# Tanh RNN with residual, then shared and routed mixture-of-experts feed-forward

A Trainium2 kernel in raw Bass, and a series of changes to it. Each change is traced through the code, then its result is given.

The sequence is cut into `NB` blocks of 128 steps; PE, ScalarE and VectorE run the recurrence one step at a time in `pe_step`, `act_step` and `dve_step`, with the input term seeded by ScalarE into column 2 of `z` in the PSUM banks `zb`. Weights and activations are split into high and low float16 parts, and the first block's steps also carry that splitting for the feed-forward weights. While block i runs its recurrence, the feed-forward of block i-1 is interleaved: two shared halves and the experts, with up products in `ub`, gates in `et` and `gt`, hidden values in `hid` and down products in `db`. VectorE accumulates each unit into `acc`, which ScalarE first fills with the residual rows and SP stores once per block. Named semaphores such as `h_hi`, `z_ready`, `hid_ready`, `added` and `seeded` order the five instruction streams.

## The inputs

The reference program's inputs, by name, type and shape:

~~~text
x: float32 [2, 2048, 512]
cond_1024: float32 [2, 512]
L0_cond_Wx: float32 [512, 512]
L0_cond_Wh: float32 [512, 512]
L0_cond_b: float32 [512]
L1_cond_router_W: float32 [1024, 8]
L1_cond_router_bias: float32 [8]
L1_cond_w1: float32 [512, 1024]
L1_cond_w3: float32 [512, 1024]
L1_cond_w2: float32 [1024, 512]
L1_cond_W1e: float32 [8, 512, 512]
L1_cond_W2e: float32 [8, 512, 512]
~~~

## The kernel

This version passes the check below.

~~~python
import math
import concourse.bass as bass
from concourse import mybir
from contextlib import ExitStack
def rnn_then_moe_kernel(
    nc: bass.Bass,
    x: bass.AP,
    cond: bass.AP,
    Wx: bass.AP,
    Wh: bass.AP,
    b_rnn: bass.AP,
    router_W: bass.AP,
    router_bias: bass.AP,
    w1: bass.AP,
    w3: bass.AP,
    w2: bass.AP,
    W1e: bass.AP,
    W2e: bass.AP,
    out: bass.AP,
):
    f32 = mybir.dt.float32
    f16 = mybir.dt.float16
    ALU = mybir.AluOpType
    ACT = mybir.ActivationFunctionType
    AX = mybir.AxisListType
    ds = bass.ds
    P = 128
    B, T, C = x.shape
    E, _, HE = W1e.shape
    HS = w1.shape[1]
    TB = P
    NB = T // TB
    KC = C // P
    N = B * TB
    HALVES = HS // HE
    JC = HE // P
    UNITS = HALVES + E
    CH = UNITS * JC
    PART = KC * C
    WS = 64.0
    GS = 2.0 * WS
    OS = 1.0 / (3.0 * GS * WS)
    HSTEPS = 16
    ESTEPS = (TB - HALVES * HSTEPS) // E
    UP_H = 12
    UP_E = ESTEPS // 2
    SL = 4
    NSH = 3 * HALVES
    NEX = 2 * E
    BIG = 1.0e30
    sc13 = nc.dram_tensor("shared_up_parts", [HALVES * JC, P, 2, 2, KC, P], f16).ap()
    sc2 = nc.dram_tensor("shared_down_parts", [HALVES, P, 2 * PART], f16).ap()
    ctx = ExitStack()
    with ctx:
        def sb(name, shape, dt):
            return ctx.enter_context(nc.sbuf_tensor(name, shape, dt))
        def sem(name):
            return ctx.enter_context(nc.semaphore(name))
        wx = sb("wx", [P, 2 * PART], f16)
        wh = sb("wh", [P, 2 * PART], f16)
        we1 = sb("we1", [P, E * 2 * PART], f16)
        we2 = sb("we2", [P, E * 2 * PART], f16)
        stream = sb("stream", [P, 2 * PART], f32)
        s13 = stream[:, 0:PART].bitcast(f16).rearrange("p (s w q k c) -> p s w q k c", s=2, w=2, q=2, k=KC)
        s2 = stream[:, PART:2 * PART].bitcast(f16)
        stage = stream[:, :].rearrange("p (s n) -> p s n", s=2)
        hp = sb("hp", [P, KC, 2, B, 1], f16)
        hist = sb("hist", [P, KC, B, TB], f32)
        xw = sb("xw", [P, KC, B, TB + 2], f32)
        pre = sb("pre", [P, KC, B, 1], f32)
        xn = sb("xn", [P, B, C], f32)
        xt = sb("xt", [P, KC, N], f32)
        xp = sb("xp", [P, 2, KC, N], f16)
        x1 = sb("x1", [P, KC, N], f32)
        x1p = sb("x1p", [P, 2, KC, N], f16)
        et = sb("et", [P, 2, N], f32)
        ut = sb("ut", [P, N], f32)
        gt = sb("gt", [P, 2, N], f32)
        hid = sb("hid", [P, JC, 2, N], f16)
        acc = sb("acc", [P, B, C], f32)
        ident = sb("ident", [P, P], f32)
        ones = sb("ones", [1, P], f32)
        ct = sb("ct", [P, KC, B, 1], f32)
        b64 = sb("b64", [P, KC], f32)
        rw = sb("rw", [P, 2 * KC, E], f32)
        rb = sb("rb", [P, B, E], f32)
        rev = sb("rev", [P, B, E], f32)
        trow = sb("trow", [1, B * E], f32)
        base = sb("base", [P, B * E], f32)
        nlog = sb("nlog", [P, B * E], f32)
        pw = sb("pw", [P, B * E], f32)
        sg = sb("sg", [P, B, E], f32)
        sel = sb("sel", [P, B, E], f32)
        m1 = sb("m1", [P, B, E], f32)
        oh1 = sb("oh1", [P, B, E], f32)
        oh2 = sb("oh2", [P, B, E], f32)
        mx = sb("mx", [P, B, 1], f32)
        den = sb("den", [P, B, 1], f32)
        okd = sb("okd", [P, B, 1], f32)
        alt = sb("alt", [P, B, 1], f32)
        gates = sb("gates", [P, B * E], f32)
        def bank(name):
            return ctx.enter_context(nc.psum_tensor(name, [P, 512], f32))
        zb = [bank(f"zb{i}") for i in range(2)]
        ub = [bank(f"ub{i}") for i in range(4)]
        db = [bank(f"db{i}") for i in range(2)]
        rbk = ub[3]
        z = [zb[i][:, 0:KC * 3 * B].rearrange("p (j c b) -> p j c b", j=KC, c=3) for i in range(2)]
        small_in = sem("small_in")
        x_in = sem("x_in")
        wxh_in = sem("wxh_in")
        staged = [sem("staged0"), sem("staged1")]
        s13_in = [sem("s13_in0"), sem("s13_in1")]
        s2_in = sem("s2_in")
        scratch_out = sem("scratch_out")
        acc_free = sem("acc_free")
        consts = sem("consts")
        ident0 = sem("ident0")
        b_scaled = sem("b_scaled")
        h0_hi = sem("h0_hi")
        t_ps = sem("t_ps")
        t_row = sem("t_row")
        w_hi = sem("w_hi")
        w_split = sem("w_split")
        z_ready = sem("z_ready")
        seeded = sem("seeded")
        pre_ready = sem("pre_ready")
        h_kept = sem("h_kept")
        h_hi = sem("h_hi")
        h_ready = sem("h_ready")
        xt_ps = sem("xt_ps")
        xt_ready = sem("xt_ready")
        xp_hi = sem("xp_hi")
        xp_ready = sem("xp_ready")
        xw_ps = sem("xw_ps")
        xw_ready = sem("xw_ready")
        x1_ready = sem("x1_ready")
        x1_hi = sem("x1_hi")
        x1p_ready = sem("x1p_ready")
        x1_rows = sem("x1_rows")
        acc_set = sem("acc_set")
        logits = sem("logits")
        nlog_ready = sem("nlog_ready")
        pow_ready = sem("pow_ready")
        chain = sem("chain")
        up_done = sem("up_done")
        act_done = sem("act_done")
        u_done = sem("u_done")
        g_done = sem("g_done")
        hid_hi = sem("hid_hi")
        hid_ready = sem("hid_ready")
        down_done = sem("down_done")
        added = sem("added")
        block = ctx.enter_context(nc.Block())
        def chunk_no(m, w, j):
            return m * CH + w * JC + j
        def unit_no(m, w):
            return m * UNITS + w
        XW_BANK = [2, 0, 1, 3]
        def to_scratch(sp, g):
            sp.wait_ge(w_split, 2 + SL * (g + 1))
            src = we2[:, (2 + g) * 2 * PART:(3 + g) * 2 * PART]
            if g < 2 * HALVES:
                w, h = g // HALVES, g % HALVES
                parts = src.rearrange("p (g n) -> p g n", n=C)
                for j in range(JC):
                    sp.dma_start(sc13[h * JC + j, :, w, :, :, :].rearrange("p q k c -> p (q k) c"),
                                 parts[:, :, j * P:(j + 1) * P]).then_inc(scratch_out, 16)
            else:
                sp.dma_start(sc2[g - 2 * HALVES, :, :], src).then_inc(scratch_out, 16)
        def x_block(sp, i):
            sp.wait_ge(xt_ps, i * 2)
            sp.dma_start(xn[:, :, :], x[:, ds(i * TB, TB), :].rearrange("b t c -> t b c")).then_inc(x_in, 16)
        def half_weights(sp, m, h, first=False):
            for j in range(JC):
                if j == 2 and h == 0 and not first:
                    block_out(sp, m - 1)
                if not (first and j < 2):
                    before = chunk_no(m, h, j - 2) if (h > 0 or j >= 2) else chunk_no(m - 1, HALVES - 1, JC - 2 + j)
                    sp.wait_ge(up_done, before + 1)
                sp.dma_start(s13[:, j % 2, :, :, :, :].rearrange("p w q k c -> p (w q k c)"),
                             sc13[h * JC + j, :, :, :, :, :].rearrange("p w q k c -> p (w q k c)"))\
                  .then_inc(s13_in[j % 2], 16)
            if not first:
                before = unit_no(m, h - 1) if h > 0 else unit_no(m - 1, HALVES - 1)
                sp.wait_ge(down_done, (before + 1) * B)
            sp.dma_start(s2, sc2[h, :, :]).then_inc(s2_in, 16)
        def block_out(sp, m):
            sp.wait_ge(added, (m + 1) * (UNITS * B) + 1)
            sp.dma_start(out[:, ds(m * TB, TB), :].rearrange("b t c -> t b c"), acc[:, :, :]).then_inc(acc_free, 16)
        @block.sync
        def _(sp):
            sp.dma_start(stage[:, 0, :].rearrange("p (k n) -> p k n", k=KC),
                         Wx.rearrange("(k p) n -> p k n", p=P)).then_inc(wxh_in, 16)
            sp.dma_start(stage[:, 1, :].rearrange("p (k n) -> p k n", k=KC),
                         Wh.rearrange("(k p) n -> p k n", p=P)).then_inc(wxh_in, 16)
            with nc.allow_non_contiguous_dma(reason="a few KB of constants, once"):
                sp.dma_start(b64[:, :], b_rnn.rearrange("(k p) -> p k", p=P)).then_inc(small_in, 16)
                sp.dma_start(acc[:, 0, 0:KC], b_rnn.rearrange("(k p) -> p k", p=P)).then_inc(acc_free, 16)
                for b in range(B):
                    sp.dma_start(ct[:, :, b, 0], cond[b, :].rearrange("(k p) -> p k", p=P)).then_inc(small_in, 16)
                sp.dma_start(rw[:, :, :], router_W.rearrange("(k p) e -> p k e", p=P)).then_inc(small_in, 16)
                for b in range(B):
                    sp.dma_start(rb[:, b, :], router_bias.rearrange("(o e) -> o e", o=1).to_broadcast([P, E]))\
                      .then_inc(small_in, 16)
            def k_rows(w, r0, c0):
                return w[r0:r0 + C, c0:c0 + C].rearrange("(k p) n -> p k n", p=P)
            shared = [k_rows(w, 0, h * HE) for w in (w1, w3) for h in range(HALVES)]
            shared += [k_rows(w2, h * HE, 0) for h in range(HALVES)]
            for g in range(NSH):
                sp.wait_ge(w_split, 2 + (SL * (g - 2) + SL if g >= 2 else 0))
                sp.dma_start(stage[:, g % 2, :].rearrange("p (k n) -> p k n", k=KC), shared[g])\
                  .then_inc(staged[g % 2], 16)
                if g >= 1:
                    to_scratch(sp, g - 1)
            for s, w in enumerate((W1e, W2e)):
                sp.wait_ge(w_split, 2 + SL * (NSH - 1 + s))
                if s == 1:
                    to_scratch(sp, NSH - 1)
                sp.dma_start(stage[:, s, :].rearrange("p (k n) -> p k n", k=KC),
                             w[0, :, :].rearrange("(k p) n -> p k n", p=P)).then_inc(staged[s], 16)
            with sp.Fori(1, E) as e:
                for s, w in enumerate((W1e, W2e)):
                    sp.wait_ge(w_split, e * (2 * SL) + (2 + SL * (NSH - 1 + s)))
                    sp.dma_start(stage[:, s, :].rearrange("p (k n) -> p k n", k=KC),
                                 w.rearrange("e r n -> (e r) n")[ds(e * C, C), :]
                                 .rearrange("(k p) n -> p k n", p=P)).then_inc(staged[s], 16)
            sp.wait_ge(w_split, 2 + SL * (NSH + NEX))
            sp.wait_ge(scratch_out, 16 * (2 * HALVES * JC + HALVES))
            half_weights(sp, 0, 0, first=True)
            half_weights(sp, 0, 1)
            with sp.Fori(1, NB) as i:
                half_weights(sp, i, 0)
                half_weights(sp, i, 1)
            block_out(sp, NB - 1)
            sp.wait_ge(acc_free, 16 * (NB + 1))
        def pool_pow(pool, m):
            pool.wait_ge(nlog_ready, m + 1)
            nc.gpsimd.tensor_tensor(pw[:, :], base[:, :], nlog[:, :], ALU.pow).then_inc(pow_ready, 1)
        @block.gpsimd
        def _(pool):
            nc.gpsimd.memset(ones[:, :], 1.0).then_inc(consts, 1)
            nc.gpsimd.memset(xw[:, :, :, TB:TB + 2], 0.0).then_inc(consts, 1)
            nc.gpsimd.memset(base[:, :], math.e).then_inc(consts, 1)
            for e in range(E):
                nc.gpsimd.memset(rev[:, :, e], float(E - e)).then_inc(consts, 1)
            nc.gpsimd.memset(ident[:, :], 0.0).then_inc(ident0, 1)
            pool.wait_ge(ident0, 1)
            nc.gpsimd.affine_select(out=ident[:, :], in_=ident[:, :], compare_op=ALU.not_equal, fill=1.0, base=0,
                                    pattern=[[-1, P]], channel_multiplier=1).then_inc(consts, 1)
            x_block(pool, 0)
            with pool.Fori(1, NB) as i:
                x_block(pool, i)
                pool_pow(pool, i - 1)
            pool_pow(pool, NB - 1)
        def wpart(w, q, k, c0, n):
            return w[:, q * PART + k * C + c0:q * PART + k * C + c0 + n]
        THREE = ((0, 0), (0, 1), (1, 0))
        def pe_step(pe, n, par):
            pe.wait_ge(h_hi, n + 1)
            for j in range(KC):
                for k in range(KC):
                    nc.tensor.matmul(z[par][:, j, 0, :], wpart(wh, 1, k, j * P, P), hp[:, k, 0, :, 0],
                                     start=(j == 0 and k == 0), stop=False, skip_group_check=True)
            pe.wait_ge(h_ready, n + 1)
            for j in range(KC):
                for k in range(KC):
                    last = nc.tensor.matmul(z[par][:, j, 0:2, :], wpart(wh, 0, k, j * P, P), hp[:, k, :, :, 0],
                                            start=False, stop=(k == KC - 1), skip_group_check=True)
            last.then_inc(z_ready, 1)
        def pe_inputs(pe, i):
            pe.wait_ge(x_in, (i + 1) * 16)
            for k in range(KC):
                for b in range(B):
                    o = (k % 2) * N + b * TB
                    last = nc.tensor.transpose(ub[k // 2][:, o:o + TB], xn[:, b, k * P:(k + 1) * P], ident[:, :])
                if k % 2 == 1:
                    last.then_inc(xt_ps, 1)
        def pe_xw(pe, i):
            pe.wait_ge(xp_ready, i + 1)
            for j in range(KC):
                if XW_BANK[j] < 2:
                    pe.wait_ge(xt_ready, (i + 1) * 2)
                if XW_BANK[j] == 3:
                    pe.wait_ge(nlog_ready, i)
                for k in range(KC):
                    for q, r in THREE:
                        last = nc.tensor.matmul(ub[XW_BANK[j]][:, 0:N], wpart(wx, q, k, j * P, P), xp[:, r, k, :],
                                                start=(k == 0 and q + r == 0), stop=(k == KC - 1 and q == 1))
                last.then_inc(xw_ps, 1)
        def pe_rows(pe, m):
            pe.wait_ge(x1_ready, m + 1)
            pe.wait_ge(added, m * (UNITS * B) + 1)
            for b in range(B):
                for k in range(KC):
                    last = nc.tensor.transpose(db[b][:, k * P:(k + 1) * P], x1[:, k, b * TB:(b + 1) * TB],
                                               ident[:, :])
                last.then_inc(x1_rows, 1)
            for b in range(B):
                o = rbk[:, b * E:(b + 1) * E]
                for k in range(KC):
                    nc.tensor.matmul(o, x1[:, k, b * TB:(b + 1) * TB], rw[:, k, :], start=(k == 0), stop=False)
                last = nc.tensor.matmul(o, ones[0:1, :], trow[0:1, b * E:(b + 1) * E], start=False, stop=True)
            last.then_inc(logits, 1)
        def half_ups(pe, m, h, todo):
            per = KC * len(THREE)
            for n in todo:
                j, r = divmod(n, 2 * per)
                w, r = divmod(r, per)
                k, t = divmod(r, len(THREE))
                if w == 0 and r == 0:
                    pe.wait_ge(s13_in[j % 2], (m * (HALVES * JC // 2) + (h * JC + j) // 2 + 1) * 16)
                    if j >= 2:
                        pe.wait_ge(hid_ready, chunk_no(m, h, j - 2) + 1)
                q, s = THREE[t]
                mm = nc.tensor.matmul(ub[2 * (j % 2) + w][:, 0:N], s13[:, j % 2, w, q, k, :], x1p[:, s, k, :],
                                      start=(r == 0), stop=(r == per - 1))
                if w == 1 and r == per - 1:
                    mm.then_inc(up_done, 1)
        def expert_ups(pe, e, todo):
            per = KC * len(THREE)
            for n in todo:
                j, r = divmod(n, per)
                k, t = divmod(r, len(THREE))
                q, s = THREE[t]
                mm = nc.tensor.matmul(ub[j][:, 0:N], we1[:, ds(e * (2 * PART) + (q * PART + k * C + j * P), P)],
                                      x1p[:, s, k, :], start=(r == 0), stop=(r == per - 1))
                if r == per - 1:
                    mm.then_inc(up_done, 1)
        def downs(pe, m, w, weights, order, todo, first_unit=False):
            for n in todo:
                b, k = order[n // len(THREE)]
                q, s = THREE[n % len(THREE)]
                first, lastk = k == 0 and n % len(THREE) == 0, k == JC - 1 and n % len(THREE) == 2
                if first:
                    if first_unit:
                        pe.wait_ge(acc_set, m * B + (b + 1))
                    else:
                        pe.wait_ge(added, unit_no(m, w) * B + (b + 2 - B))
                if n % len(THREE) == 0:
                    pe.wait_ge(hid_ready, chunk_no(m, w, k) + 1)
                mm = nc.tensor.matmul(db[b][:, :], hid[:, k, s, b * TB:(b + 1) * TB], weights(q, k),
                                      start=first, stop=lastk)
                if lastk:
                    mm.then_inc(down_done, 1)
        H_ORDER = [(b, k) for b in range(B) for k in range(JC - 1)] + [(b, JC - 1) for b in range(B)]
        E_ORDER = [(b, k) for b in range(B) for k in range(JC)]
        DOWNS = B * JC * len(THREE)
        def pe_half(pe, m, h, step0, rnn=True):
            ups = 2 * JC * KC * len(THREE)
            for s in range(HSTEPS):
                if rnn:
                    pe_step(pe, step0 + s, s % 2)
                if s < UP_H:
                    half_ups(pe, m, h, range(s * ups // UP_H, (s + 1) * ups // UP_H))
                else:
                    r = HSTEPS - UP_H
                    if s == UP_H:
                        pe.wait_ge(s2_in, (m * HALVES + h + 1) * 16)
                    downs(pe, m, h, lambda q, k: s2[:, q * PART + k * C:q * PART + (k + 1) * C], H_ORDER,
                          range((s - UP_H) * DOWNS // r, (s - UP_H + 1) * DOWNS // r), first_unit=(h == 0))
        def pe_expert(pe, m, e, step0, rnn=True):
            ups = JC * KC * len(THREE)
            for s in range(ESTEPS):
                if rnn:
                    pe_step(pe, step0 + s, s % 2)
                if s < UP_E:
                    expert_ups(pe, e, range(s * ups // UP_E, (s + 1) * ups // UP_E))
                else:
                    r = ESTEPS - UP_E
                    downs(pe, m, e + HALVES,
                          lambda q, k: we2[:, ds(e * (2 * PART) + (q * PART + k * C), C)], E_ORDER,
                          range((s - UP_E) * DOWNS // r, (s - UP_E + 1) * DOWNS // r))
        @block.tensor
        def _(pe):
            pe.wait_ge(consts, E + 4)
            pe.wait_ge(small_in, 16 * (4 + B))
            for b in range(B):
                for k in range(KC):
                    last = nc.tensor.matmul(rbk[0:1, b * E:(b + 1) * E], ct[:, k, b, :], rw[:, KC + k, :],
                                            start=(k == 0), stop=(k == KC - 1))
            last.then_inc(t_ps, 1)
            pe.wait_ge(t_row, 1)
            pe_inputs(pe, 0)
            pe.wait_ge(w_split, 1)
            pe_xw(pe, 0)
            pe.wait_ge(w_split, 2)
            pe.wait_ge(seeded, 2)
            with pe.Fori(0, TB // SL) as g:
                for s in range(SL):
                    pe_step(pe, g * SL + s, s % 2)
            with pe.Fori(1, NB) as i:
                pe_inputs(pe, i)
                pe_rows(pe, i - 1)
                pe_xw(pe, i)
                pe.wait_ge(seeded, i * (TB + 2) + 2)
                pe.wait_ge(x1p_ready, i)
                for h in range(HALVES):
                    pe_half(pe, i - 1, h, i * TB + h * HSTEPS)
                with pe.Fori(0, E) as e:
                    pe_expert(pe, i - 1, e, i * TB + e * ESTEPS + HALVES * HSTEPS)
            pe_rows(pe, NB - 1)
            pe.wait_ge(nlog_ready, NB)
            pe.wait_ge(x1p_ready, NB)
            for h in range(HALVES):
                pe_half(pe, NB - 1, h, 0, rnn=False)
            with pe.Fori(0, E) as e:
                pe_expert(pe, NB - 1, e, 0, rnn=False)
        def act_step(act, n, t, par):
            act.wait_ge(pre_ready, n + 1)
            nc.scalar.activation(hp[:, :, 0, :, :], pre[:, :, :, :], ACT.Tanh, scale=1.0 / WS).then_inc(h_hi, 1)
            nc.scalar.activation(hist[:, :, :, ds(t, 1)], pre[:, :, :, :], ACT.Tanh, scale=1.0 / WS)\
              .then_inc(h_kept, 1)
            act_seed(t + 2, par)
        def act_seed(t, par):
            nc.scalar.activation(z[par][:, :, 2, :], xw[:, :, :, ds(t, 1)].rearrange("p j b o -> p j (b o)"),
                                 ACT.Copy).then_inc(seeded, 1)
        def act_inputs(act, i):
            for c in range(2):
                act.wait_ge(xt_ps, i * 2 + (c + 1))
                nc.scalar.activation(xt[:, 2 * c:2 * c + 2, :].rearrange("p k n -> p (k n)"), ub[c][:, :], ACT.Copy)\
                  .then_inc(xt_ready, 1)
            act.wait_ge(xt_ready, (i + 1) * 2)
            nc.scalar.activation(xp[:, 0, :, :], xt[:, :, :], ACT.Copy).then_inc(xp_hi, 1)
        def act_xw(act, i):
            for j in range(KC):
                act.wait_ge(xw_ps, i * KC + (j + 1))
                nc.scalar.activation(xw[:, j, :, 0:TB], ub[XW_BANK[j]][:, 0:N].rearrange("p (b t) -> p b t", b=B),
                                     ACT.Identity, bias=b64[:, j:j + 1]).then_inc(xw_ready, 1)
            act.wait_ge(xw_ready, (i + 1) * KC)
            for t in range(2):
                act_seed(t, t)
        def act_rows(act, m):
            act.wait_ge(x1_ready, m + 1)
            nc.scalar.activation(x1p[:, 0, :, :], x1[:, :, :], ACT.Copy).then_inc(x1_hi, 1)
            act.wait_ge(acc_free, (m + 1) * 16)
            for b in range(B):
                act.wait_ge(x1_rows, m * B + (b + 1))
                nc.scalar.activation(acc[:, b, :], db[b][:, :], ACT.Copy).then_inc(acc_set, 1)
            act.wait_ge(logits, m + 1)
            nc.scalar.activation(nlog[:, :], rbk[:, 0:B * E], ACT.Copy, scale=-1.0).then_inc(nlog_ready, 1)
        def act_gate(act, m, w, j, bank_no, func, scale):
            act.wait_ge(up_done, chunk_no(m, w, j) + 1)
            nc.scalar.activation(et[:, j % 2, :], ub[bank_no][:, 0:N], func, scale=scale).then_inc(act_done, 1)
        def act_hi(act, m, w, j, g, scale, done):
            act.wait_ge(done, (m * (HALVES * JC) + w * JC + j if done is g_done else chunk_no(m, w, j)) + 1)
            nc.scalar.activation(hid[:, j, 0, :], g[:, j % 2, :], ACT.Copy, scale=scale).then_inc(hid_hi, 1)
        H_GATE = {3 * (j + 1): j for j in range(JC)}
        E_GATE = {2: 0, 3: 1, 5: 2, 6: 3}
        def act_half(act, m, h, step0, t0, rnn=True):
            for s in range(HSTEPS):
                if rnn:
                    act_step(act, step0 + s, t0 + s, s % 2)
                if s in H_GATE:
                    act_gate(act, m, h, H_GATE[s], 2 * (H_GATE[s] % 2), ACT.Tanh, 0.5 / WS)
                if s - 1 in H_GATE:
                    act_hi(act, m, h, H_GATE[s - 1], gt, 1.0, g_done)
        def act_expert(act, m, e, step0, t0, rnn=True):
            for s in range(ESTEPS):
                if rnn:
                    act_step(act, step0 + s, t0 + s, s % 2)
                if s - 1 in E_GATE:
                    act_hi(act, m, e + HALVES, E_GATE[s - 1], et, GS, act_done)
                if s in E_GATE:
                    if E_GATE[s] >= 2:
                        act.wait_ge(hid_ready, chunk_no(m, e + HALVES, E_GATE[s] - 2) + 1)
                    act_gate(act, m, e + HALVES, E_GATE[s], E_GATE[s], ACT.Gelu, 1.0 / WS)
        def split_hi(act, dst, src):
            nc.scalar.activation(dst, src, ACT.Copy, scale=WS).then_inc(w_hi, 1)
        @block.scalar
        def _(act):
            n = PART // SL
            act.wait_ge(consts, E + 4)
            act.wait_ge(small_in, 16 * (4 + B))
            nc.scalar.activation(hp[:, :, 0, :, :], ct[:, :, :, :], ACT.Gelu).then_inc(h0_hi, 1)
            act.wait_ge(h0_hi, 1)
            nc.scalar.activation(hp[:, :, 0, :, :], ct[:, :, :, :], ACT.Copy).then_inc(h_hi, 1)
            act.wait_ge(t_ps, 1)
            nc.scalar.activation(trow[0:1, :], rbk[0:1, 0:B * E], ACT.Copy).then_inc(t_row, 1)
            act_inputs(act, 0)
            for g, w in enumerate((wx, wh)):
                act.wait_ge(wxh_in, 16 * 2)
                nc.scalar.activation(w[:, 0:PART], stage[:, g, :], ACT.Copy, scale=WS).then_inc(w_hi, 1)
            act.wait_ge(b_scaled, 1)
            act_xw(act, 0)
            for g in range(NSH):
                act.wait_ge(staged[g % 2], 16 * (g // 2 + 1))
                for s in range(SL):
                    act_step(act, g * SL + s, g * SL + s, s % 2)
                    o = (2 + g) * 2 * PART + s * n
                    split_hi(act, we2[:, o:o + n], stage[:, g % 2, s * n:(s + 1) * n])
            with act.Fori(0, E) as e:
                for c, w in enumerate((we1, we2)):
                    act.wait_ge(staged[c], e * 16 + 16 * (NSH // 2 + 1))
                    for s in range(SL):
                        t = e * (2 * SL) + (NSH * SL + c * SL + s)
                        act_step(act, t, t, s % 2)
                        if c == 1 and s == 0:
                            act.wait_ge(scratch_out, 16 * (2 * HALVES * JC + HALVES))
                        split_hi(act, w[:, ds(e * (2 * PART) + s * n, n)], stage[:, c, s * n:(s + 1) * n])
            with act.Fori((NSH + NEX), TB // SL) as g:
                for s in range(SL):
                    act_step(act, g * SL + s, g * SL + s, s % 2)
            with act.Fori(1, NB) as i:
                act.wait_ge(x1_ready, i)
                act_inputs(act, i)
                act_rows(act, i - 1)
                act_xw(act, i)
                for h in range(HALVES):
                    act_half(act, i - 1, h, i * TB + h * HSTEPS, h * HSTEPS)
                with act.Fori(0, E) as e:
                    act_expert(act, i - 1, e, i * TB + e * ESTEPS + HALVES * HSTEPS,
                               e * ESTEPS + HALVES * HSTEPS)
            act_rows(act, NB - 1)
            for h in range(HALVES):
                act_half(act, NB - 1, h, 0, 0, rnn=False)
            with act.Fori(0, E) as e:
                act_expert(act, NB - 1, e, 0, 0, rnn=False)
        def dve_step(dve, n, t, par):
            dve.wait_ge(z_ready, n + 1)
            nc.vector.tensor_reduce(pre[:, :, :, 0], z[par].rearrange("p j c b -> p j b c"), axis=AX.X, op=ALU.add)\
              .then_inc(pre_ready, 1)
            dve.wait_ge(h_hi, n + 2)
            dve.wait_ge(h_kept, n + 1)
            nc.vector.tensor_tensor(hp[:, :, 1, :, :], hist[:, :, :, ds(t, 1)], hp[:, :, 0, :, :], ALU.subtract)\
              .then_inc(h_ready, 1)
        def dve_inputs(dve, i):
            dve.wait_ge(xp_hi, i + 1)
            nc.vector.tensor_tensor(xp[:, 1, :, :], xt[:, :, :], xp[:, 0, :, :], ALU.subtract).then_inc(xp_ready, 1)
        CHAIN = 26
        def dve_gates(dve, m):
            count = [0]
            def link(ins):
                count[0] += 1
                ins.then_inc(chain, 1)
                dve.wait_ge(chain, m * CHAIN + count[0])
            def pick(onehot):
                link(nc.vector.tensor_reduce(mx[:, :, 0], sel[:, :, :], axis=AX.X, op=ALU.max))
                link(nc.vector.tensor_tensor(m1[:, :, :], sel[:, :, :], mx[:, :, :].to_broadcast([P, B, E]),
                                             ALU.is_ge))
                link(nc.vector.tensor_tensor(m1[:, :, :], m1[:, :, :], rev[:, :, :], ALU.mult))
                link(nc.vector.tensor_reduce(mx[:, :, 0], m1[:, :, :], axis=AX.X, op=ALU.max))
                link(nc.vector.tensor_tensor(onehot[:, :, :], m1[:, :, :], mx[:, :, :].to_broadcast([P, B, E]),
                                             ALU.is_equal))
            dve.wait_ge(pow_ready, m + 1)
            link(nc.vector.tensor_scalar(pw[:, :], pw[:, :], 1.0, None, ALU.add))
            link(nc.vector.reciprocal(sg[:, :, :].rearrange("p b e -> p (b e)"), pw[:, :]))
            link(nc.vector.tensor_tensor(sel[:, :, :], sg[:, :, :], rb[:, :, :], ALU.add))
            pick(oh1)
            link(nc.vector.scalar_tensor_tensor(out=sel[:, :, :], in0=oh1[:, :, :], scalar=-BIG, in1=sel[:, :, :],
                                                op0=ALU.mult, op1=ALU.add))
            pick(oh2)
            link(nc.vector.tensor_tensor(m1[:, :, :], oh1[:, :, :], oh2[:, :, :], ALU.add))
            link(nc.vector.tensor_tensor(oh1[:, :, :], m1[:, :, :], sg[:, :, :], ALU.mult))
            link(nc.vector.tensor_reduce(den[:, :, 0], oh1[:, :, :], axis=AX.X, op=ALU.add))
            link(nc.vector.tensor_scalar(okd[:, :, :], den[:, :, :], 1e-9, OS, ALU.is_gt, ALU.mult))
            link(nc.vector.tensor_scalar(alt[:, :, :], okd[:, :, :], -0.5, 0.5 * OS, ALU.mult, ALU.add))
            link(nc.vector.tensor_scalar(den[:, :, :], den[:, :, :], 1e-9, None, ALU.add))
            link(nc.vector.reciprocal(den[:, :, :], den[:, :, :]))
            link(nc.vector.tensor_tensor(den[:, :, :], den[:, :, :], okd[:, :, :], ALU.mult))
            for b in range(B):
                link(nc.vector.tensor_scalar(oh2[:, b, :], m1[:, b, :], alt[:, b, :], None, ALU.mult))
            for b in range(B):
                link(nc.vector.scalar_tensor_tensor(out=gates[:, b * E:(b + 1) * E], in0=oh1[:, b, :],
                                                    scalar=den[:, b, :], in1=oh2[:, b, :],
                                                    op0=ALU.mult, op1=ALU.add))
            assert count[0] == CHAIN
        def dve_x1(dve, m):
            dve.wait_ge(h_kept, (m + 1) * TB)
            nc.vector.tensor_tensor(x1[:, :, :], xt[:, :, :], hist[:, :, :, :].rearrange("p k b t -> p k (b t)"),
                                    ALU.add).then_inc(x1_ready, 1)
        def dve_rows(dve, m):
            dve.wait_ge(x1_hi, m + 1)
            nc.vector.tensor_tensor(x1p[:, 1, :, :], x1[:, :, :], x1p[:, 0, :, :], ALU.subtract)\
              .then_inc(x1p_ready, 1)
            dve_gates(dve, m)
        def dve_silu(dve, m, h, j):
            a, b = ub[2 * (j % 2)][:, 0:N], ub[2 * (j % 2) + 1][:, 0:N]
            dve.wait_ge(act_done, chunk_no(m, h, j) + 1)
            nc.vector.scalar_tensor_tensor(out=ut[:, :], in0=et[:, j % 2, :], scalar=1.0, in1=a,
                                           op0=ALU.add, op1=ALU.mult).then_inc(u_done, 1)
            dve.wait_ge(u_done, m * (HALVES * JC) + (h * JC + j + 1))
            nc.vector.scalar_tensor_tensor(out=gt[:, j % 2, :], in0=ut[:, :], scalar=GS / (2.0 * WS * WS), in1=b,
                                           op0=ALU.mult, op1=ALU.mult).then_inc(g_done, 1)
        def dve_lo(dve, m, w, j, g, scale):
            dve.wait_ge(hid_hi, chunk_no(m, w, j) + 1)
            nc.vector.scalar_tensor_tensor(out=hid[:, j, 1, :], in0=g[:, j % 2, :], scalar=scale,
                                           in1=hid[:, j, 0, :], op0=ALU.mult, op1=ALU.subtract)\
               .then_inc(hid_ready, 1)
        def dve_add(dve, m, w, b, scalar):
            dve.wait_ge(down_done, unit_no(m, w) * B + (b + 1))
            nc.vector.scalar_tensor_tensor(out=acc[:, b, :], in0=db[b][:, :], scalar=scalar, in1=acc[:, b, :],
                                           op0=ALU.mult, op1=ALU.add).then_inc(added, 1)
        def dve_half(dve, m, h, step0, t0, rnn=True):
            for s in range(HSTEPS):
                if rnn:
                    dve_step(dve, step0 + s, t0 + s, s % 2)
                if s in H_GATE:
                    dve_silu(dve, m, h, H_GATE[s])
                if s - 1 in H_GATE:
                    dve_lo(dve, m, h, H_GATE[s - 1], gt, 1.0)
                if s == HSTEPS - 1:
                    for b in range(B):
                        dve.wait_ge(added, unit_no(m, h) * B + (b + 1))
                        dve_add(dve, m, h, b, OS)
        def dve_expert(dve, m, e, step0, t0, rnn=True):
            for s in range(ESTEPS):
                if rnn:
                    dve_step(dve, step0 + s, t0 + s, s % 2)
                if s - 1 in E_GATE:
                    dve_lo(dve, m, e + HALVES, E_GATE[s - 1], et, GS)
                for b, at in ((0, UP_E + 3), (1, ESTEPS - 1)):
                    if s == at:
                        dve.wait_ge(added, unit_no(m, e + HALVES) * B + (b + 1))
                        dve_add(dve, m, e + HALVES, b, gates[:, ds(e + b * E, 1)])
        def split_lo(dve, count, dst, hi, src):
            dve.wait_ge(w_hi, count)
            nc.vector.scalar_tensor_tensor(out=dst, in0=src, scalar=WS, in1=hi, op0=ALU.mult, op1=ALU.subtract)\
              .then_inc(w_split, 1)
        @block.vector
        def _(dve):
            n = PART // SL
            dve.wait_ge(consts, E + 4)
            dve.wait_ge(small_in, 16 * (4 + B))
            nc.vector.tensor_scalar(b64[:, :], b64[:, :], WS, None, ALU.mult).then_inc(b_scaled, 1)
            nc.vector.memset(gates[:, :], 0.0).then_inc(added, 1)
            dve.wait_ge(h_hi, 1)
            nc.vector.tensor_tensor(hp[:, :, 1, :, :], ct[:, :, :, :], hp[:, :, 0, :, :], ALU.subtract)\
              .then_inc(h_ready, 1)
            dve_inputs(dve, 0)
            for g, w in enumerate((wx, wh)):
                split_lo(dve, g + 1, w[:, PART:2 * PART], w[:, 0:PART], stage[:, g, :])
            dve.wait_ge(xw_ready, KC)
            for g in range(NSH):
                for s in range(SL):
                    dve_step(dve, g * SL + s, g * SL + s, s % 2)
                    o = (2 + g) * 2 * PART + s * n
                    split_lo(dve, 2 + g * SL + s + 1, we2[:, PART + o:PART + o + n], we2[:, o:o + n],
                             stage[:, g % 2, s * n:(s + 1) * n])
            with dve.Fori(0, E) as e:
                for c, w in enumerate((we1, we2)):
                    for s in range(SL):
                        t = e * (2 * SL) + (NSH * SL + c * SL + s)
                        dve_step(dve, t, t, s % 2)
                        split_lo(dve, t + 3, w[:, ds(e * (2 * PART) + (PART + s * n), n)],
                                 w[:, ds(e * (2 * PART) + s * n, n)], stage[:, c, s * n:(s + 1) * n])
            with dve.Fori((NSH + NEX), TB // SL) as g:
                for s in range(SL):
                    dve_step(dve, g * SL + s, g * SL + s, s % 2)
            with dve.Fori(1, NB) as i:
                dve_x1(dve, i - 1)
                dve_inputs(dve, i)
                dve_rows(dve, i - 1)
                dve.wait_ge(acc_set, i * B)
                dve.wait_ge(xw_ready, (i + 1) * KC)
                for h in range(HALVES):
                    dve_half(dve, i - 1, h, i * TB + h * HSTEPS, h * HSTEPS)
                with dve.Fori(0, E) as e:
                    dve_expert(dve, i - 1, e, i * TB + e * ESTEPS + HALVES * HSTEPS,
                               e * ESTEPS + HALVES * HSTEPS)
            dve_x1(dve, NB - 1)
            dve_rows(dve, NB - 1)
            dve.wait_ge(acc_set, NB * B)
            for h in range(HALVES):
                dve_half(dve, NB - 1, h, 0, 0, rnn=False)
            with dve.Fori(0, E) as e:
                dve_expert(dve, NB - 1, e, 0, 0, rnn=False)
_INS = ["x", "cond_1024", "L0_cond_Wx", "L0_cond_Wh", "L0_cond_b", "L1_cond_router_W", "L1_cond_router_bias",
        "L1_cond_w1", "L1_cond_w3", "L1_cond_w2", "L1_cond_W1e", "L1_cond_W2e"]
def kernel(**inputs):
    import numpy as _np
    import concourse.bacc as _bacc
    from concourse import mybir as _mybir
    from concourse.bass_utils import run_bass_kernel_spmd as _run
    nc = _bacc.Bacc("TRN2", target_bir_lowering=False, num_devices=1)
    arrays, args = {}, []
    for name in _INS:
        a = _np.ascontiguousarray(inputs[name])
        arrays[f"in_{name}"] = a
        args.append(nc.dram_tensor(f"in_{name}", a.shape, _mybir.dt.from_np(a.dtype), kind="ExternalInput").ap())
    shape = inputs["x"].shape
    args.append(nc.dram_tensor("out_0", shape, _mybir.dt.float32, kind="ExternalOutput").ap())
    rnn_then_moe_kernel(nc, *args)
    r = _run(nc, [arrays], core_ids=[0])
    return r.results[0]["out_0"]
~~~

## The check

Each version is built for the chip and then run in the instruction-level simulator with its race detector on. The run must end, and the outputs must be finite and agree with the reference within bounds. A version can fail by a data race (a PSUM bank conflict among them), a semaphore race, a deadlock, NaN or inf, wrong values, a read of memory that it has not written, or a refusal by the build. The simulator fills memory that was never written with NaN and refuses most reads of bytes that still belong to an earlier tile.

## Change 1, to the kernel above

~~~diff
--- before.py
+++ after.py
@@ -290,7 +290,7 @@
                 last.then_inc(xw_ps, 1)
         def pe_rows(pe, m):
             pe.wait_ge(x1_ready, m + 1)
-            pe.wait_ge(added, m * (UNITS * B) + 1)
+            pe.wait_ge(added, m * (UNITS * B))
             for b in range(B):
                 for k in range(KC):
                     last = nc.tensor.transpose(db[b][:, k * P:(k + 1) * P], x1[:, k, b * TB:(b + 1) * TB],
~~~

The wait on `added` at the top of `pe_rows` is lowered by one, to `m * (UNITS * B)`, while the `memset` of `gates` still contributes one count. Two things are to be checked: whether the last `dve_add` of the preceding block has read `db[1]` before `pe_rows` transposes into it, and whether `x1_ready` at `m + 1` is signalled only after that block's adds.

`added` takes one count from the `memset` of `gates` and one from each `dve_add`, so the adds of all blocks before m bring it to `m * (UNITS * B) + 1`. The new value is met with one add outstanding: the last expert's add with `b` = 1, which reads `db[1]`. Every add that reads `db[0]` is inside the count. For m = 0 the wait asks for 0, and these transposes are the first use of `db`.

The line just above is `pe.wait_ge(x1_ready, m + 1)`. `x1_ready` rises once per `dve_x1`, so m + 1 belongs to the call for block m. On VectorE that call opens trip i = m + 1, or follows the loop for the last block. The outstanding add is issued at `s == ESTEPS - 1` of the last `dve_expert` in trip i = m, directly ahead of it. The Trainium skill's PSUM page calls VectorE's queue strict FIFO, so once `dve_x1` has completed, the add has consumed `db[1]`. The transposes come after that read.

Verdict: it passes the check.

Result: the version passed the check.

## Change 2, to the kernel above

~~~diff
--- before.py
+++ after.py
@@ -336,7 +336,7 @@
                     if first_unit:
                         pe.wait_ge(acc_set, m * B + (b + 1))
                     else:
-                        pe.wait_ge(added, unit_no(m, w) * B + (b + 2 - B))
+                        pe.wait_ge(added, unit_no(m, w) * B + (b + 1 - B))
                 if n % len(THREE) == 0:
                     pe.wait_ge(hid_ready, chunk_no(m, w, k) + 1)
                 mm = nc.tensor.matmul(db[b][:, :], hid[:, k, s, b * TB:(b + 1) * TB], weights(q, k),
~~~

In `downs`, the wait on `added` for every unit but a block's first is lowered by one, to `unit_no(m, w) * B + (b + 1 - B)`. Two things are to be checked: whether the previous unit's `dve_add` has read `db[b]` before the opening matmul overwrites it, and whether `hid_ready` for the unit's first chunk is signalled only after that add.

Write U for `unit_no(m, w)`, with `B` = 2. The add of unit U-1 into row b is add number 2U-1+b, and the `memset` of `gates` makes the count 2U+b once it is done. The wait now asks for 2U+b-1, one short. For U = 1 and b = 0 it asks for 1, which the `memset` alone supplies, so this count leaves the read of `db[b]` uncovered.

The opening matmul has `k == 0` and `n % len(THREE) == 0`, so for either b the line `pe.wait_ge(hid_ready, chunk_no(m, w, k) + 1)` also stands before it, with k = 0. `hid_ready` rises once per `dve_lo`, in chunk order, so that value comes from this unit's chunk 0. A half issues its adds at step 15 and an expert at `UP_E + 3` and `ESTEPS - 1`; the next unit's first `dve_lo` comes in the following call, at step 4 or 3. The Trainium skill's PSUM page states that VectorE's queue is strict FIFO. When that `dve_lo` signals, both earlier adds have consumed their `db[b]`.

Verdict: it passes the check.

Result: the version passed the check.

## Change 3, to the kernel above

~~~diff
--- before.py
+++ after.py
@@ -601,7 +601,7 @@
                     dve_lo(dve, m, h, H_GATE[s - 1], gt, 1.0)
                 if s == HSTEPS - 1:
                     for b in range(B):
-                        dve.wait_ge(added, unit_no(m, h) * B + (b + 1))
+                        dve.wait_ge(added, unit_no(m, h) * B + b)
                         dve_add(dve, m, h, b, OS)
         def dve_expert(dve, m, e, step0, t0, rnn=True):
             for s in range(ESTEPS):
~~~

In `dve_half`, the wait on `added` before each `dve_add` is lowered by one, while the `memset` of `gates` still contributes one count. Two things are to be checked: whether the earlier add into the same `acc[:, b, :]` has completed before `dve_add` reads it, and whether the first half's adds find `acc` already written by `act_rows`.

With U for `unit_no(m, h)` and `B` = 2, the add of unit U into row b is preceded by 2U+b adds and by the `memset`, a count of 2U+b+1. The wait now asks for 2U+b, so only the add directly in front may be outstanding. For b = 0 that is unit U-1's add into `acc[:, 1, :]`; for b = 1 it is this unit's add into `acc[:, 0, :]`. The earlier add into the same row is unit U-1's, and it brings the count to exactly 2U+b. The wait therefore covers it. At U = 0 and b = 0 only the `memset` may be open, and this add takes the constant `OS`, not `gates`.

`act_rows` writes `acc[:, b, :]` with `.then_inc(acc_set, 1)`, two counts per block. Before the halves of block i-1 VectorE passes `dve.wait_ge(acc_set, i * B)`, and after the loop `dve.wait_ge(acc_set, NB * B)`. Both rows of the block are in place before its first half adds, and `down_done` inside `dve_add` still covers `db[b]`.

Verdict: it passes the check.

Result: the version passed the check.

## Change 4, on top of change 2

~~~diff
--- before.py
+++ after.py
@@ -113,7 +113,7 @@
         s13_in = [sem("s13_in0"), sem("s13_in1")]
         s2_in = sem("s2_in")
         scratch_out = sem("scratch_out")
-        acc_free = sem("acc_free")
+        out_done = sem("out_done")
         consts = sem("consts")
         ident0 = sem("ident0")
         b_scaled = sem("b_scaled")
@@ -186,8 +186,8 @@
                 sp.wait_ge(down_done, (before + 1) * B)
             sp.dma_start(s2, sc2[h, :, :]).then_inc(s2_in, 16)
         def block_out(sp, m):
-            sp.wait_ge(added, (m + 1) * (UNITS * B) + 1)
-            sp.dma_start(out[:, ds(m * TB, TB), :].rearrange("b t c -> t b c"), acc[:, :, :]).then_inc(acc_free, 16)
+            sp.wait_ge(added, (m + 1) * (UNITS * B))
+            sp.dma_start(out[:, ds(m * TB, TB), :].rearrange("b t c -> t b c"), acc[:, :, :]).then_inc(out_done, 16)
         @block.sync
         def _(sp):
             sp.dma_start(stage[:, 0, :].rearrange("p (k n) -> p k n", k=KC),
@@ -196,7 +196,6 @@
                          Wh.rearrange("(k p) n -> p k n", p=P)).then_inc(wxh_in, 16)
             with nc.allow_non_contiguous_dma(reason="a few KB of constants, once"):
                 sp.dma_start(b64[:, :], b_rnn.rearrange("(k p) -> p k", p=P)).then_inc(small_in, 16)
-                sp.dma_start(acc[:, 0, 0:KC], b_rnn.rearrange("(k p) -> p k", p=P)).then_inc(acc_free, 16)
                 for b in range(B):
                     sp.dma_start(ct[:, :, b, 0], cond[b, :].rearrange("(k p) -> p k", p=P)).then_inc(small_in, 16)
                 sp.dma_start(rw[:, :, :], router_W.rearrange("(k p) e -> p k e", p=P)).then_inc(small_in, 16)
@@ -233,7 +232,7 @@
                 half_weights(sp, i, 0)
                 half_weights(sp, i, 1)
             block_out(sp, NB - 1)
-            sp.wait_ge(acc_free, 16 * (NB + 1))
+            sp.wait_ge(out_done, 16 * NB)
         def pool_pow(pool, m):
             pool.wait_ge(nlog_ready, m + 1)
             nc.gpsimd.tensor_tensor(pw[:, :], base[:, :], nlog[:, :], ALU.pow).then_inc(pow_ready, 1)
@@ -290,7 +289,7 @@
                 last.then_inc(xw_ps, 1)
         def pe_rows(pe, m):
             pe.wait_ge(x1_ready, m + 1)
-            pe.wait_ge(added, m * (UNITS * B) + 1)
+            pe.wait_ge(added, m * (UNITS * B))
             for b in range(B):
                 for k in range(KC):
                     last = nc.tensor.transpose(db[b][:, k * P:(k + 1) * P], x1[:, k, b * TB:(b + 1) * TB],
@@ -385,7 +384,6 @@
             pe.wait_ge(w_split, 1)
             pe_xw(pe, 0)
             pe.wait_ge(w_split, 2)
-            pe.wait_ge(seeded, 2)
             with pe.Fori(0, TB // SL) as g:
                 for s in range(SL):
                     pe_step(pe, g * SL + s, s % 2)
@@ -393,7 +391,7 @@
                 pe_inputs(pe, i)
                 pe_rows(pe, i - 1)
                 pe_xw(pe, i)
-                pe.wait_ge(seeded, i * (TB + 2) + 2)
+                pe.wait_ge(xw_ready, (i + 1) * KC)
                 pe.wait_ge(x1p_ready, i)
                 for h in range(HALVES):
                     pe_half(pe, i - 1, h, i * TB + h * HSTEPS)
@@ -433,7 +431,7 @@
         def act_rows(act, m):
             act.wait_ge(x1_ready, m + 1)
             nc.scalar.activation(x1p[:, 0, :, :], x1[:, :, :], ACT.Copy).then_inc(x1_hi, 1)
-            act.wait_ge(acc_free, (m + 1) * 16)
+            act.wait_ge(out_done, m * 16)
             for b in range(B):
                 act.wait_ge(x1_rows, m * B + (b + 1))
                 nc.scalar.activation(acc[:, b, :], db[b][:, :], ACT.Copy).then_inc(acc_set, 1)
@@ -462,8 +460,6 @@
                 if s - 1 in E_GATE:
                     act_hi(act, m, e + HALVES, E_GATE[s - 1], et, GS, act_done)
                 if s in E_GATE:
-                    if E_GATE[s] >= 2:
-                        act.wait_ge(hid_ready, chunk_no(m, e + HALVES, E_GATE[s] - 2) + 1)
                     act_gate(act, m, e + HALVES, E_GATE[s], E_GATE[s], ACT.Gelu, 1.0 / WS)
         def split_hi(act, dst, src):
             nc.scalar.activation(dst, src, ACT.Copy, scale=WS).then_inc(w_hi, 1)
@@ -601,7 +597,7 @@
                     dve_lo(dve, m, h, H_GATE[s - 1], gt, 1.0)
                 if s == HSTEPS - 1:
                     for b in range(B):
-                        dve.wait_ge(added, unit_no(m, h) * B + (b + 1))
+                        dve.wait_ge(added, unit_no(m, h) * B + b)
                         dve_add(dve, m, h, b, OS)
         def dve_expert(dve, m, e, step0, t0, rnn=True):
             for s in range(ESTEPS):
@@ -611,7 +607,7 @@
                     dve_lo(dve, m, e + HALVES, E_GATE[s - 1], et, GS)
                 for b, at in ((0, UP_E + 3), (1, ESTEPS - 1)):
                     if s == at:
-                        dve.wait_ge(added, unit_no(m, e + HALVES) * B + (b + 1))
+                        dve.wait_ge(added, unit_no(m, e + HALVES) * B + b)
                         dve_add(dve, m, e + HALVES, b, gates[:, ds(e + b * E, 1)])
         def split_lo(dve, count, dst, hi, src):
             dve.wait_ge(w_hi, count)
@@ -623,7 +619,6 @@
             dve.wait_ge(consts, E + 4)
             dve.wait_ge(small_in, 16 * (4 + B))
             nc.vector.tensor_scalar(b64[:, :], b64[:, :], WS, None, ALU.mult).then_inc(b_scaled, 1)
-            nc.vector.memset(gates[:, :], 0.0).then_inc(added, 1)
             dve.wait_ge(h_hi, 1)
             nc.vector.tensor_tensor(hp[:, :, 1, :, :], ct[:, :, :, :], hp[:, :, 0, :, :], ALU.subtract)\
               .then_inc(h_ready, 1)
~~~

The change replaces `acc_free` with `out_done`, rebases the `added` counts without the `gates` memset, and drops or replaces waits on `seeded` and `hid_ready`. Two things are to be checked: whether each block's first two seeds in `z` are written before `dve_step` reduces them, and whether `dve_lo` has read each half of `et` before an expert's `act_gate` rewrites it, including with `rnn=False`.

In block 0 PE goes from `pe_xw(pe, 0)` through `pe.wait_ge(w_split, 2)` into `pe_step` for step 0, which waits for `h_hi` and `h_ready` at 1. Those come from the startup copy and subtraction of `ct`. ScalarE issues `act_seed(0, 0)` later, at the end of `act_xw`, after `xw_ready` reaches 4; `xw_ps` ties it only to the matmuls of `pe_xw`. The step's 32 matmuls write columns 0 and 1 of `z[0]` while the seed writes column 2, all in bank `zb[0]` on the same partitions. The two engines are unordered there and can meet in that bank at the same time, which the Trainium skill's PSUM page calls a bank collision. `dve_step` waits for `z_ready`, which does not include the seed either. In later blocks `xw_ready` likewise rises before the seeds.

For `et`, with the recurrence running, `act_step` at step 5 waits for a `pre_ready` that VectorE issues after chunk 0's `dve_lo` at step 3. With `rnn=False` the gate for chunk 2 waits only for `up_done`, so it races that `dve_lo`. This second fault lies in the last block; the startup collision is met first.

Verdict: it fails with a data race.

Result: the version failed with a data race.

~~~text
PsumBankConflict: PSUM bank conflict (core 0): Activation WRITE(zb0) and the earlier PE WRITE(zb0) both use PSUM bank 0, partitions 0-31, and nothing orders them: the earlier instruction is PE instruction #96 and engine Activation is only synchronized with PE instructions through #64. Two engines may not access one 2048-byte PSUM bank within the same 32-partition quadrant at the same time, reads included and whether or not their bytes overlap (here partitions 0-127 on PE and 0-127 on Activation): the bank is one single-ported RAM per partition and the hardware does not arbitrate. On trn2 the NEFF runs to completion and NRT reports TRAINIUM_NC_ERROR_TYPE_PSUM_COLLISION (NRT_EXEC_COMPLETED_WITH_ERR, code 1004), a colliding read can return corrupted data and a colliding Activation or DVE write is mostly dropped; measured for every pairing of a PE write, an Activation read or write and a DVE read or write in one block, clean across quadrants and across banks. Order the two with a semaphore wait, or put them on different banks. (neuron-cc's scheduler fences such pairs, in a pass concourse does not run; Tile serializes the accesses to each PSUM bank.)
[cut]
~~~

## Change 5, on top of change 1

~~~diff
--- before.py
+++ after.py
@@ -113,7 +113,7 @@
         s13_in = [sem("s13_in0"), sem("s13_in1")]
         s2_in = sem("s2_in")
         scratch_out = sem("scratch_out")
-        acc_free = sem("acc_free")
+        out_done = sem("out_done")
         consts = sem("consts")
         ident0 = sem("ident0")
         b_scaled = sem("b_scaled")
@@ -186,8 +186,8 @@
                 sp.wait_ge(down_done, (before + 1) * B)
             sp.dma_start(s2, sc2[h, :, :]).then_inc(s2_in, 16)
         def block_out(sp, m):
-            sp.wait_ge(added, (m + 1) * (UNITS * B) + 1)
-            sp.dma_start(out[:, ds(m * TB, TB), :].rearrange("b t c -> t b c"), acc[:, :, :]).then_inc(acc_free, 16)
+            sp.wait_ge(added, (m + 1) * (UNITS * B))
+            sp.dma_start(out[:, ds(m * TB, TB), :].rearrange("b t c -> t b c"), acc[:, :, :]).then_inc(out_done, 16)
         @block.sync
         def _(sp):
             sp.dma_start(stage[:, 0, :].rearrange("p (k n) -> p k n", k=KC),
@@ -196,7 +196,6 @@
                          Wh.rearrange("(k p) n -> p k n", p=P)).then_inc(wxh_in, 16)
             with nc.allow_non_contiguous_dma(reason="a few KB of constants, once"):
                 sp.dma_start(b64[:, :], b_rnn.rearrange("(k p) -> p k", p=P)).then_inc(small_in, 16)
-                sp.dma_start(acc[:, 0, 0:KC], b_rnn.rearrange("(k p) -> p k", p=P)).then_inc(acc_free, 16)
                 for b in range(B):
                     sp.dma_start(ct[:, :, b, 0], cond[b, :].rearrange("(k p) -> p k", p=P)).then_inc(small_in, 16)
                 sp.dma_start(rw[:, :, :], router_W.rearrange("(k p) e -> p k e", p=P)).then_inc(small_in, 16)
@@ -233,7 +232,7 @@
                 half_weights(sp, i, 0)
                 half_weights(sp, i, 1)
             block_out(sp, NB - 1)
-            sp.wait_ge(acc_free, 16 * (NB + 1))
+            sp.wait_ge(out_done, 16 * NB)
         def pool_pow(pool, m):
             pool.wait_ge(nlog_ready, m + 1)
             nc.gpsimd.tensor_tensor(pw[:, :], base[:, :], nlog[:, :], ALU.pow).then_inc(pow_ready, 1)
@@ -336,7 +335,7 @@
                     if first_unit:
                         pe.wait_ge(acc_set, m * B + (b + 1))
                     else:
-                        pe.wait_ge(added, unit_no(m, w) * B + (b + 2 - B))
+                        pe.wait_ge(added, unit_no(m, w) * B + (b + 1 - B))
                 if n % len(THREE) == 0:
                     pe.wait_ge(hid_ready, chunk_no(m, w, k) + 1)
                 mm = nc.tensor.matmul(db[b][:, :], hid[:, k, s, b * TB:(b + 1) * TB], weights(q, k),
@@ -433,7 +432,7 @@
         def act_rows(act, m):
             act.wait_ge(x1_ready, m + 1)
             nc.scalar.activation(x1p[:, 0, :, :], x1[:, :, :], ACT.Copy).then_inc(x1_hi, 1)
-            act.wait_ge(acc_free, (m + 1) * 16)
+            act.wait_ge(out_done, m * 16)
             for b in range(B):
                 act.wait_ge(x1_rows, m * B + (b + 1))
                 nc.scalar.activation(acc[:, b, :], db[b][:, :], ACT.Copy).then_inc(acc_set, 1)
@@ -601,7 +600,7 @@
                     dve_lo(dve, m, h, H_GATE[s - 1], gt, 1.0)
                 if s == HSTEPS - 1:
                     for b in range(B):
-                        dve.wait_ge(added, unit_no(m, h) * B + (b + 1))
+                        dve.wait_ge(added, unit_no(m, h) * B + b)
                         dve_add(dve, m, h, b, OS)
         def dve_expert(dve, m, e, step0, t0, rnn=True):
             for s in range(ESTEPS):
@@ -611,7 +610,7 @@
                     dve_lo(dve, m, e + HALVES, E_GATE[s - 1], et, GS)
                 for b, at in ((0, UP_E + 3), (1, ESTEPS - 1)):
                     if s == at:
-                        dve.wait_ge(added, unit_no(m, e + HALVES) * B + (b + 1))
+                        dve.wait_ge(added, unit_no(m, e + HALVES) * B + b)
                         dve_add(dve, m, e + HALVES, b, gates[:, ds(e + b * E, 1)])
         def split_lo(dve, count, dst, hi, src):
             dve.wait_ge(w_hi, count)
@@ -623,7 +622,6 @@
             dve.wait_ge(consts, E + 4)
             dve.wait_ge(small_in, 16 * (4 + B))
             nc.vector.tensor_scalar(b64[:, :], b64[:, :], WS, None, ALU.mult).then_inc(b_scaled, 1)
-            nc.vector.memset(gates[:, :], 0.0).then_inc(added, 1)
             dve.wait_ge(h_hi, 1)
             nc.vector.tensor_tensor(hp[:, :, 1, :, :], ct[:, :, :, :], hp[:, :, 0, :, :], ALU.subtract)\
               .then_inc(h_ready, 1)
~~~

The change replaces `acc_free` with `out_done`, removes the startup DMA into `acc` and the `memset` of `gates`, and rebases the waits on both counts. Two things are to be checked: whether every wait on `added` still covers the adds its reader or writer depends on, and whether `out_done` at `m * 16` keeps `act_rows` from overwriting `acc` before the previous block is stored.

`added` now rises only in `dve_add`. With U a unit number and `B` = 2, the add of unit U into row b is number 2U+b+1. `block_out` asks for `(m + 1) * (UNITS * B)`, every add of block m; `pe_rows` asks for `m * (UNITS * B)`, every earlier block. `downs` asks for 2U+b-1, exactly unit U-1's add from `db[b]`. `dve_half` and `dve_expert` ask for 2U+b, all adds in front. `gates` needs no fill: the last two links of `dve_gates` write `gates[:, b * E:(b + 1) * E]` for both b and wait on `chain` before the experts read it.

`block_out` gives `out_done` 16 per block, so `m * 16` in `act_rows` means blocks 0 to m-1 are stored. Store m needs the adds of block m, which follow `acc_set` from `act_rows` for m, which follows store m-1; two stores never share the count in flight. Store m-1 waits for the adds of block m-1, and the SP waits ahead of it ask for no work of block m, so no circle forms. For m = 0 the value is 0, and the copies from `db` are the first access to `acc`, covering both rows.

Verdict: it passes the check.

Result: the version passed the check.
